# A change to a kernel

A Trainium2 kernel in raw Bass. Each change is traced through the code before it is run; then its result is given, and at the end why.

## The inputs

From the reference program:

~~~python
kernel_name = 'mk_conv_preact_d4_conv_nhwc768_r4_c496a2'
~~~

The reference program's inputs, by name, type and shape:

~~~text
x: float32 [16, 14, 14, 192]
L0_conv_Wx: float32 [576, 192]
L0_conv_bx: float32 [576]
L0_conv_Wh: float32 [576, 192]
L0_conv_bh: float32 [576]
L0_conv_Wp: float32 [192, 192]
L1_conv_qkv_w: float32 [192, 576]
L1_conv_qkv_b: float32 [576]
L1_conv_proj_w: float32 [192, 192]
L1_conv_proj_b: float32 [192]
L1_conv_rel_pos_h: float32 [31, 16]
L1_conv_rel_pos_w: float32 [31, 16]
L2_conv_gate_w: float32 [8, 192]
L2_conv_fc1_w: float32 [8, 512, 192]
L2_conv_fc1_b: float32 [8, 512]
L2_conv_fc2_w: float32 [8, 192, 512]
L2_conv_fc2_b: float32 [8, 192]
L2_conv_w1_w: float32 [512, 192]
L2_conv_w1_b: float32 [512]
L2_conv_w3_w: float32 [512, 192]
L2_conv_w3_b: float32 [512]
L2_conv_w2_w: float32 [192, 512]
L2_conv_w2_b: float32 [192]
L3_conv_qkv_w: float32 [576, 192]
L3_conv_qkv_b: float32 [576]
L3_conv_proj_w: float32 [192, 192]
L3_conv_proj_b: float32 [192]
L3_conv_rel_pos_h: float32 [27, 16]
L3_conv_rel_pos_w: float32 [27, 16]
~~~

## The kernel

This version passes the check below. Parts that the changes do not touch are left out, as marked.

~~~python
import numpy as np
import concourse.bass as bass
from concourse import mybir
from contextlib import ExitStack
f32, f32r = mybir.dt.float32, mybir.dt.float32r
bf16, fp16 = mybir.dt.bfloat16, mybir.dt.float16
ALU = mybir.AluOpType
ACT = mybir.ActivationFunctionType
AXIS = mybir.AxisListType
B, H, W, C = 16, 14, 14, 192
T = H * W
N = B * T
CP, CB = 96, 2
HEADS, HD = 12, 16
PAIRS = HEADS // 2
# ... lines 16 to 18 left out
TB = 2 * T
NT = N // TB
TH = T // 2
# ... lines 22 to 37 left out
    def ps(self, name, banks=1):
        return self.stack.enter_context(self.nc.psum_tensor(f"{self.tag}_{name}", [128, banks, 512], f32))
    def sem(self, name):
        self.sems.append(self.nc.alloc_semaphore(f"{self.tag}_{name}"))
        return self.sems[-1]
class GroupNorm:
    CHUNK = 4
    def __init__(self, s, x, xh, xl, place=None, in_psum=None, moments=None, taken=None, avg=None, loads=True):
        self.x, self.xh, self.xl, self.moments = x, xh, xl, moments
# ... lines 47 to 57 left out
        self.taken, self.avg_here = taken, avg is not None
# ... lines 59 to 93 left out
    def load_x(self, sp, x_dram, chunks=None):
# ... lines 95 to 154 left out
    def low(self, eng, b, k):
        cols = slice(b * T, (b + 1) * T)
# ... lines 157 to 205 left out
        self.moments, self.stats, self.widths = moments, stats, widths
# ... lines 207 to 216 left out
def split(eng, whole, high, low, high_ready, low_ready, count):
    eng.tensor_copy(high, whole).then_inc(high_ready, 1)
    eng.wait_ge(high_ready, count + 1)
    eng.tensor_tensor(low, whole, high.bitcast(f32), ALU.subtract).then_inc(low_ready, 1)
# ... lines 221 to 223 left out
        last = pe.matmul(out, w(k), x(k), start=start and n == 0, stop=stop and n == len(terms) - 1)
    return last
def gru_inputs(nc, x_in, group_avg, x_sb, xh, xl, wx_dram, gates_in, cand_in, ahead):
    ROWS_X = CP + 2
    with Scope(nc, "gi") as s:
# ... lines 229 to 232 left out
        ps = s.ps("ps", 4)
        in_psum = s.ps("xn", 2)
# ... lines 235 to 237 left out
        loaded, wh_ready, wl_ready, row_ready = s.sem("loaded"), s.sem("wh_ready"), s.sem("wl_ready"), s.sem("ones_rows")
# ... lines 239 to 318 left out
def gru(nc, gates_in, cand_in, state, w, bhn, ident32, wo_dram, wo, ahead):
    with Scope(nc, "gru") as s:
# ... lines 321 to 349 left out
        with nc.Block() as block:
# ... lines 351 to 480 left out
            def _(act):
                act.wait_ge(scale_ready, 2)
                act.activation(wp[:, 0], w[:, 0], ACT.Copy, scale=scale[:, 0:1]).then_inc(first_high, 1)
                act.activation(wp[:, 2], w[:, 1], ACT.Copy, scale=scale[:, 0:1]).then_inc(second_high, 1)
# ... lines 485 to 492 left out
def gru_out(nc, state, wo, x_sb, x_dram, stored, moments, w_raw, w_parts, xh):
    PARTS = 3
    with Scope(nc, "go") as s:
        sh, sl = s.sb("sh", [128, PARTS, 2, TB], f32r), s.sb("sl", [128, PARTS, 2, TB], f32r)
        padded = s.sem("padded")
        taken = Moments(s, moments, s.sb("stats", [128, CB, B, 6]), (CP, CP))
        ps = s.ps("ps", 4)
        high, low, summed, added = (s.sem(n) for n in ("high", "low", "summed", "added"))
# ... lines 501 to 506 left out
        with nc.Block() as block:
# ... lines 508 to 513 left out
            def _(act):
                for n in range(NT):
                    if n >= PARTS:
                        act.wait_ge(summed, 2 * (n - PARTS) + 2)
                        act.wait_ge(low, n - PARTS + 1)
                    act.activation(part(sh, n), whole(n), ACT.Copy).then_inc(high, 1)
                    if n == 3:
                        act.activation(wh[:, :, :, :], w_raw[0][:, :, :, :], ACT.Copy).then_inc(w_high, 1)
                    if n == 5:
                        act.activation(wvh[:, :, :], w_raw[1][:, :, :], ACT.Copy).then_inc(w_high, 1)
            @block.tensor
            def _(pe):
                for n in range(NT):
                    pe.wait_ge(low, n + 1)
# ... lines 528 to 534 left out
            def _(pool):
                for n in range(NT):
# ... lines 537 to 539 left out
                    pool.tensor_tensor(part(sl, n), whole(n), part(sh, n).bitcast(f32), ALU.subtract).then_inc(low, 1)
# ... lines 541 to 544 left out
            def _(dve):
# ... lines 546 to 548 left out
                for n in range(NT):
# ... lines 550 to 554 left out
                    if n >= 1:
                        taken.tile(dve, lambda k, cols: x_sb[:, k, cols], n - 1, added)
                taken.tile(dve, lambda k, cols: x_sb[:, k, cols], NT - 1, added)
def gru_layer(nc, ins, x_in, y_out, x_sb, x_stored, moments, ahead):
    with Scope(nc, "l0") as s:
        arena = Arena(nc, s, "l0_arena", AT_AVG + CP)
# ... lines 561 to 568 left out
        with Scope(nc, "l0s") as s2:
            state = s2.sb("state", [128, T + 1, 2, B])
            wo = [s2.sb(n, [128, 2, CB, CP], f32r) for n in ("wo_high", "wo_low")]
# ... lines 572 to 575 left out
HALVES = 2 * B
# ... lines 577 to 592 left out
    def place(self, at, *shape, dt=f32):
        self.count += 1
        return self.nc.alloc_sbuf_tensor_at(f"{self.name}_{self.count}", [128, *shape], dt, offset=self.base + 4 * at)
QUADS = HEADS // 4
ROWS = 104
Q_ROWS, REL_ROWS = 0, 48
AT_REL = 4 * N
AT_W = AT_REL + 2 * 28 * 56
AT_WO = AT_W + 2 * (QUADS * CB * 128 + CB * C)
AT_Q = AT_WO + 2 * QUADS * C
# ... lines 603 to 612 stand in the diff
        self.base = -(-nc.sbuf_base // 32) * 32
    def place(self, at, *shape, dt=f32):
        self.count += 1
        return self.nc.alloc_sbuf_tensor_at(f"{self.tag}_ahead_{self.count}", [128, *shape], dt, offset=self.base + 4 * at)
    def weights(self):
        at, parts = AT_W, []
        for dims in ((QUADS, CB, 128), (CB, C), (QUADS, CB, CP)):
            for part in range(2):
                parts.append(self.place(at, *dims, dt=f32r))
                at += int(np.prod(dims))
        return parts
def attention_layer(nc, tag, ins, x_in, y_out, qk_dram, rel_dram, sums_dram, rec_dram, given=None, kept=None, extra=(), taken=None, ahead=None, x_here=None, x_stored=None):
# ... lines 625 to 648 stand in the diff
            w_raw.append(arena.place(at, *dims))
# ... lines 650 to 656 stand in the diff
            at += (3 if part else 2) * QUADS * TB
        hn, oh, ol = tail
        spread = arena.place(at, N, dt=f32r)[:2 * HEADS]
        rh, rl = arena.place(AT_REL, 28, 56, dt=f32r), arena.place(AT_REL + 28 * 56, 28, 56, dt=f32r)
        at = AT_W
        w_split = []
        for dims in ((QUADS, CB, 128), (CB, C), (QUADS, CB, CP)):
            if dims == (QUADS, CB, CP):
                at = AT_WO
            for part in range(2):
                w_split.append(arena.place(at, *dims, dt=f32r))
                at += int(np.prod(dims))
# ... lines 669 to 675 stand in the diff
        pick = s.sb("pick", [2 * HEADS, QUADS, 128], f32r)
        sums = s.sb("sums", [TH, 32])
        rec_parts = s.sb("rec_parts", [TH, 2, 32], f32r)
# ... lines 679 to 702 stand in the diff
        spread_summed, hn_ready, oh_ready, ol_ready, y_summed, added, stored = (
            s.sem(n) for n in "spread_summed hn_ready oh_ready ol_ready y_summed added stored".split())
        def qk_of(quad):
# ... lines 706 to 712 stand in the diff
                return tile.rearrange("p (b h w) -> p h b w", b=B, h=H)[:, n:n + 2, :, :]
            return tile.rearrange("p (b h w) -> p w b h", b=B, h=H)[:, n:n + 2, :, :]
        def rel_bank(r):
# ... lines 716 to 729 stand in the diff
                rel(j)
                if j % 4 == 3:
                    item(NT + j // 4)
        def last_order(item, value):
            for n in range(2 * NT - 3):
                item(NT + 3 + n)
                if n < 8:
                    for i in range(EARLY_V + 2 * n, EARLY_V + 2 * n + 2):
                        value(i)
        with nc.Block() as block:
            @block.sync
            def _(sp):
# ... lines 742 to 768 left out
                def store_qk(quad, half, terms=range(5)):
                    sp.wait_ge(item_low, NT * quad + 4 * half + 4)
                    cols = slice(half * N // 2, (half + 1) * N // 2)
                    for n in terms:
                        rows, term, part = ((slice(0, 128), 0, 0), (slice(0, 64), 1, 1), (slice(64, 128), 1, 0),
                                            (slice(0, 64), 2, 0), (slice(64, 128), 2, 1))[n]
                        sp.dma_start(qk_dram[quad, rows, term, cols].bitcast(f32), qk_of(quad)[rows, part, cols].bitcast(f32)).then_inc(qk_stored[quad], 16)
                def store_rel(quad, which):
                    sp.wait_ge(rel_low, REL * quad + 7 * which + 7)
                    for part in range(2):
                        sp.dma_start(rel_dram[quad, :, 2 * part + which, :].bitcast(f32),
                                     rel_tile(REL * quad + 7 * which)[64 * part:64 * part + 56, :].bitcast(f32)).then_inc(rel_stored, 16)
                def load(p, part, piece):
                    quad, at = divmod(p, 2)
                    cols = slice(part * EACH * T, (part + 1) * EACH * T)
                    if piece == 0:
                        if p == 0:
                            sp.wait_ge(filled, 2)
                        else:
                            sp.wait_ge(t_summed, B * (p - 1) + EACH * (part + 1))
                        sp.wait_ge(qk_stored[quad], 160)
                    if piece == (0 if p == 0 else 2):
                        sp.wait_ge(rel_stored, 64 * (quad + 1))
                    if p == 0 and piece == 2:
                        sp.wait_ge(q_padded, 1)
                    qk = qk_dram[quad].rearrange("(a g h r) c n -> a g r c h n", a=2, g=2, h=2)[:, at].rearrange("a r c h n -> a (r c) h n")
                    rel = rel_dram[quad].rearrange("(g h r) c n -> g r c h n", g=2, h=2)[at].rearrange("r c h n -> (r c) h n")
# ... lines 796 to 809 stand in the diff
                def store_reciprocals(h):
                    p, half = divmod(h, 2)
                    sp.wait_ge(rec_low, h + 1)
                    sp.dma_start(rec_dram[half, :, 2 * p:2 * p + 2, :].rearrange("a h (c n) -> (h c) a n", n=32).bitcast(f32),
                                 rec_parts[:, :, :].bitcast(f32)).then_inc(rec_stored, 16)
                def load_spread(half):
                    sp.wait_ge(rec_stored, 16 * (2 * PAIRS - 1 + half))
                    cols = slice(half * N // 2, (half + 1) * N // 2)
                    sp.dma_start(spread[:, cols].bitcast(f32), rec_dram[half].rearrange("a h n -> (a h) n").bitcast(f32)).then_inc(spread_in[half], 16)
                def main_step(i):
# ... lines 820 to 827 left out
                    if i - 1 in rel_of_step and rel_of_step[i - 1] % 7 == 6:
                        quad, j = divmod(rel_of_step[i - 1], REL)
                        store_rel(quad, j // 7)
                    n = (i - 2 * B - REL_STEPS[-1] - 2) // 4
                    if i == 2 * B + REL_STEPS[-1] + 2 + 4 * n and 0 <= n < NT:
                        if n == 0:
                            sp.wait_ge(rel_summed, QUADS * REL)
# ... lines 835 to 843 stand in the diff
                        store_reciprocals((i - 21) // 8)
                for half in range(2):
                    store_qk(0, half)
# ... lines 847 to 850 left out
                for part in range(PARTS):
                    for piece in range(LOADS):
                        load(0, part, piece)
                for half in range(2):
                    store_qk(1, half)
# ... lines 856 to 861 stand in the diff
                store_reciprocals(2 * PAIRS - 1)
                load_spread(1)
# ... lines 864 to 872 left out
            def _(pool):
                if padded is None:
                    pool.memset(xh[CP:, :, :].bitcast(f32), 0.0).then_inc(pad_ready, 1)
                    pool.wait_ge(pad_ready, 1)
                    pool.memset(xh[CP:CP + 1, 0, :].bitcast(f32), 1.0).then_inc(row_ready, 1)
                    pool.wait_ge(row_ready, 1)
                pool.wait_ge(const_in, 16)
                for head in range(2):
                    pool.tensor_copy(k[:, head, :].rearrange("p (b t) -> p b t", b=B),
                                     sel.rearrange("p (b t) -> p b t", b=1).to_broadcast([128, B, T])).then_inc(filled, 1)
                pool.wait_ge(rel_in, 32 if len(w_ahead) < 6 else 16)
                split(pool, w_raw[2][:, :, :], rh[:, :, :], rl[:, :, :], rh_ready, rl_ready, 0)
                if len(w_ahead) < 6:
# ... lines 886 to 896 stand in the diff
                def split_reciprocals(h):
                    pool.wait_ge(rec_ready, h + 1)
                    if h:
                        pool.wait_ge(rec_stored, 16 * h)
                    pool.tensor_copy(rec_parts[:, 0, :], sums[:, :]).then_inc(rec_high, 1)
                    pool.wait_ge(rec_high, h + 1)
# ... lines 903 to 919 stand in the diff
                    split_reciprocals(h)
                for n in range(NT):
# ... lines 922 to 926 left out
            def _(pe):
                def item(c):
                    quad, n = divmod(c, NT)
# ... lines 930 to 939 left out
                def value(i):
                    if i >= 2:
                        pe.wait_ge(v_ready, i - 1)
# ... lines 943 to 948 left out
                    last.then_inc(v_summed, 1)
                def rel(r):
                    quad, j = divmod(r, REL)
# ... lines 952 to 956 left out
                    high, low = (qk_of(quad)[:, part, :].rearrange("p (b h w) -> p h w b", b=B, h=H) for part in range(2))
# ... lines 958 to 966 left out
                def logits_by_query(g):
                    p, b = divmod(g, B)
                    if b % EACH == 0:
                        pe.wait_ge(quarter_in[b // EACH], 16 * LOADS * (p + 1))
                    if g >= 1:
                        pe.wait_ge(max_ready, g)
                    keys = slice(b * T, (b + 1) * T)
# ... lines 974 to 979 left out
                def logits_by_key(g):
                    b = g % B
                    if g >= 2:
                        pe.wait_ge(p_ready, g - 1)
                    queries = slice(b * T, (b + 1) * T)
                    both = unit[:TH, :].rearrange("p (a t) -> p a t", a=1).to_broadcast([TH, 2, TH])
                    for head in range(2):
                        bank = ps[:TH, T_BANK + 2 * (g % 2) + head, :TB]
                        for half in range(2):
                            keys = slice(b * T + half * TH, b * T + (half + 1) * TH)
                            pe.matmul(bank[:, half * T:half * T + T], k[:, head, keys], q[:, head, queries],
                                      start=half == 0, stop=False, skip_group_check=True)
                    pe.wait_ge(max_ready, g + 1)
                    for head in range(2):
                        bank = ps[:TH, T_BANK + 2 * (g % 2) + head, :TB].rearrange("p (k t) -> p k t", k=2)
                        for half in range(2):
                            n = 2 * head + half
                            last = pe.matmul(bank[:, :, half * TH:(half + 1) * TH], mt[:TH, g % 2, n:n + 1].to_broadcast([TH, TH]), both,
# ... lines 998 to 1017 stand in the diff
                else:
                    norm.tensor_given(pe, mean_sums, var_sums, source_sums)
# ... lines 1020 to 1022 left out
                if padded is None:
                    pe.wait_ge(row_ready, 1)
# ... lines 1025 to 1033 left out
                pe.wait_ge(item_low, QUADS * NT)
                pe.wait_ge(v_ready, 2 * B)
                pe.wait_ge(rel_low, REL)
                pe.wait_ge(ones_ready, 2)
                pe.wait_ge(ident_ready, 1)
                for i in range(IMAGES + LAG):
                    if i < IMAGES:
# ... lines 1041 to 1050 stand in the diff
                def spread_tile(n):
                    if n % (NT // 2) == 0:
                        pe.wait_ge(spread_in[n // (NT // 2)], 16)
                    if n >= 1:
                        pe.wait_ge(hn_ready, QUADS * n)
                    for c in range(QUADS):
# ... lines 1057 to 1060 left out
                for n in range(NT):
# ... lines 1062 to 1066 left out
                    for m in range(CB):
                        product3(pe, ps[:CP, 4 + 2 * (n % 2) + m, :TB], lambda c: woh[:, c, m, :], lambda c: wol[:, c, m, :],
                                 lambda c: oh[:, n % 3, c, :], lambda c: ol[:, n % 3, c, :], blocks=QUADS).then_inc(y_summed, 1)
            @block.scalar
            def _(act):
                def item(c):
                    quad, n = divmod(c, NT)
# ... lines 1074 to 1079 left out
                    if c == 2 * NT:
                        act.wait_ge(rel_summed, REL)
                        act.wait_ge(qk_stored[0], 160)
                    if c == 0:
                        act.wait_ge(weights_in, 16 if w_ahead else 48)
                    act.wait_ge(item_summed, c + 1)
# ... lines 1086 to 1092 stand in the diff
                        if x_stored is not None:
                            act.wait_ge(x_stored, 16 * NT)
                    if r >= REL and r % 7 == 0 and r > REL:
                        act.wait_ge(rel_stored, 32 * (r // 7))
                    act.wait_ge(rel_summed, r + 1)
                    act.activation(rel_out(r, 0), rel_sums(r), ACT.Copy).then_inc(rel_high, 1)
# ... lines 1099 to 1103 left out
                def constants():
                    act.wait_ge(const_in, 16)
                    act.activation(unit[:TH, :], ident[:TH, :], ACT.Copy).then_inc(ident_ready, 1)
                    act.wait_ge(pick_in, 16)
                    act.activation(pick[:, :, :], pick_raw[:, :, :], ACT.Copy).then_inc(pick_ready, 1)
                if ahead is None:
                    constants()
                norm.scalar(act, var_sums, lambda n: first_items(n - 1) if n >= 1 else None)
                first_items(NT - 1)
                if ahead is not None:
# ... lines 1114 to 1142 stand in the diff
                    act.wait_ge(hn_ready, QUADS * n + QUADS)
                    if n >= 3:
                        act.wait_ge(y_summed, 2 * n - 4)
                    act.activation(oh[:, n % 3, :, :], hn[:, n % 2, :, :], ACT.Copy).then_inc(oh_ready, 1)
            @block.vector
            def _(dve):
                def item(c):
                    quad, n = divmod(c, NT)
# ... lines 1151 to 1155 left out
                    tile = qk_of(quad)
                    cols = slice(n * TB, (n + 1) * TB)
                    dve.scalar_tensor_tensor(tile[:, 1, cols], ps[:, c % 4, :TB], signs[:, 0:1], tile[:, 0, cols].bitcast(f32),
                                             ALU.mult, ALU.subtract).then_inc(item_low, 1)
# ... lines 1160 to 1175 stand in the diff
                if given is None:
                    norm.statistics(dve, mean_sums)
                else:
                    norm.spread_of_groups(dve, mean_sums, source_sums)
                if not w_ahead:
                    dve.wait_ge(weights_in, 48)
                    split(dve, w_raw[0][:, :, :, :], wh[:, :, :, :], wl[:, :, :, :], w_high, w_low, 0)
                    split(dve, w_raw[1][:, :, :], wvh[:, :, :], wvl[:, :, :], wv_high, wv_low, 0)
                norm.normalize(dve, alone=True, between=lambda b: item(b // 2 - 2) if b >= 4 and b % 2 == 0 and b < B else None)
                item(NT - 2)
                item(NT - 1)
# ... lines 1187 to 1198 stand in the diff
                        if i >= 2:
# ... lines 1200 to 1219 stand in the diff
                        dve.tensor_tensor(hn[:, n % 2, c, :], ps[:, c, :TB], o_quad[c][:, n * TB:(n + 1) * TB], ALU.mult).then_inc(hn_ready, 1)
                divide(0)
# ... lines 1222 to 1237 left out
def route(nc, ins, x_dram, arena, rows_dram, logits, ident, packed, w13, w2s, wh, wl, w2h, w2l, moments, averages, choices):
    CHUNK, SLOTS = 4, 4
# ... lines 1240 to 1243 left out
    with Scope(nc, "ro") as s:
# ... lines 1245 to 1250 left out
        ps = s.ps("ps", 4)
# ... lines 1252 to 1255 left out
        eps_ready, mean_ready, mean_copied, dev_ready, dev2, spread_ready, var_ready = (
            s.sem(n) for n in "eps_ready mean_ready mean_copied dev_ready dev2 spread_ready var_ready".split())
        std_ready, rstd_ready, shift_ready, xn_ready, xh_ready = (
            s.sem(n) for n in "std_ready rstd_ready shift_ready xn_ready xh_ready".split())
        la_ready, lb_ready, gate_ready, const_ready = (s.sem(n) for n in "la_ready lb_ready gate_ready const_ready".split())
        turned, even_rows, odd_rows = (s.sem(n) for n in "turned even_rows odd_rows".split())
        choices_in = s.sem("choices_in")
        ahead_in, high_ready, low_ready = s.sem("ahead_in"), s.sem("high_ready"), s.sem("low_ready")
        stored = [s.sem(f"stored{n}") for n in range(SLOTS)]
# ... lines 1265 to 1269 left out
        with nc.Block() as block:
            @block.sync
            def _(sp):
# ... lines 1273 to 1281 left out
                for i in range(HALVES):
# ... lines 1283 to 1286 left out
                    sp.dma_start(rows_dram[i * TH:(i + 1) * TH].rearrange("t (k c) -> t k c", k=2),
                                 rows[:TH, i % SLOTS, :, :]).then_inc(stored[i % SLOTS], 16)
# ... lines 1289 to 1291 left out
                for slot in range(SLOTS):
                    sp.wait_ge(stored[slot], 16 * HALVES // SLOTS)
# ... lines 1294 to 1315 left out
            def _(pe):
                pe.matmul(source_sums, avg[:, :], moments[:CP, :, :, 0], start=True, stop=True).then_inc(source_ready, 1)
# ... lines 1318 to 1327 left out
                for i in range(HALVES):
# ... lines 1329 to 1342 left out
                    pe.matmul(out[:, 144:280], part(b, LB)[:64, tok], rl[:, :], start=False, stop=True, skip_group_check=True).then_inc(turned, 1)
            @block.scalar
            def _(act):
# ... lines 1346 to 1350 left out
                for b in range(B + 2):
                    if b == 9:
                        act.wait_ge(ahead_in, 32)
                        act.activation(wh[:, :, :, :], w13[:, :, :, :], ACT.Copy).then_inc(high_ready, 1)
                    if b == 11:
                        act.activation(w2h[:, :, :], w2s[:, :, :], ACT.Copy).then_inc(high_ready, 1)
# ... lines 1357 to 1362 left out
                    if b >= 2:
                        i = 2 * (b - 2)
                        act.wait_ge(turned, i + 1)
                        if i >= SLOTS:
                            act.wait_ge(stored[i % SLOTS], 16 * (i // SLOTS))
                        act.activation(logits[:TH, i, :], ps[:TH, i % 4, 128:152], ACT.Copy).then_inc(even_rows, 1)
                        act.activation(rows[:TH, i % SLOTS, :, :], ps[:TH, i % 4, :304].rearrange("p (k c) -> p k c", k=2)[:, :, :128],
                                       ACT.Copy).then_inc(even_rows, 1)
            @block.vector
            def _(dve):
# ... lines 1373 to 1376 left out
                dve.tensor_tensor(dev[:, :, :], moments[:CP, :, :, 0], mean_s[:, :, :], ALU.subtract).then_inc(dev_ready, 1)
# ... lines 1378 to 1380 left out
                dve.tensor_tensor(spread[:, :, :], spread[:, :, :], moments[:CP, :, :, 1], ALU.add).then_inc(spread_ready, 1)
# ... lines 1382 to 1401 left out
                for b in range(B + 3):
# ... lines 1403 to 1416 left out
                    if b >= 3:
# ... lines 1418 to 1420 left out
                        if i >= SLOTS:
                            dve.wait_ge(stored[i % SLOTS], 16 * (i // SLOTS))
# ... lines 1423 to 1431 left out
def mixture(nc, ins, x_dram, y_dram, arena, rows_dram, picked_dram, logits, ident, packed, wh, wl, w2h, w2l, moments, ahead, choices):
    GATHERS, OUTS, LAG = 6, 4, 5
# ... lines 1434 to 1441 left out
    at = AT_SHARED
# ... lines 1443 to 1456 left out
    with Scope(nc, "mx") as s:
# ... lines 1458 to 1472 left out
        over_steps, before = s.sb("over_steps", [128, E, 25]), s.sb("before", [128, E, E])
        slot, block_no, lane = (s.sb(n, [128, 2, HALVES]) for n in "slot block_no lane".split())
# ... lines 1475 to 1477 left out
        at = 0
        cut = []
# ... lines 1480 to 1483 left out
        ps = s.ps("ps", 8)
# ... lines 1485 to 1507 left out
        with nc.Block() as block:
# ... lines 1509 to 1612 left out
            def _(pe):
# ... lines 1614 to 1681 left out
                def weigh(b, e):
# ... lines 1683 to 1686 left out
                    def w(f):
                        halves = experts[:, bass.ds(e, 1), LOW0:].rearrange("p a (h x) -> p (a h) x", h=2)
# ... lines 1689 to 1809 left out
            def _(dve):
# ... lines 1811 to 1850 left out
                def allot():
# ... lines 1852 to 1869 left out
                    dve.scalar_tensor_tensor(lane[:TH, :, :].rearrange("p k i -> p (k i)"), block_no[:TH, :, :].rearrange("p k i -> p (k i)"),
                                             -float(LANES), slot[:TH, :, :].rearrange("p k i -> p (k i)"), ALU.mult, ALU.add).then_inc(slots_ready, 1)
# ... lines 1872 to 1944 left out
                def low(b):
# ... lines 1946 to 1991 left out
        arena = Arena(nc, s, "l2_arena", ARENA)
# ... lines 1993 to 2000 left out
def build(nc, ins, out):
# ... lines 2002 to 2004 left out
    def halves(x):
        return x.rearrange("(k p) n -> p k n", k=CB)
    with Scope(nc, "to") as s:
        moments, x_stored = s.sb("moments", [128, 2, B, 2]), s.sem("x_stored")
# ... lines 2009 to 2016 left out
        later = dict(weights=third.weights(), avg=dict(avg=third.place(AT_AVG, 2, 2, 128), avg_out=third.place(AT_AVG + 512, 2, CB, CP)))
# ... lines 2018 to 2028 left out
    for head in range(HEADS):
        pick[[head, HEADS + head], head // 4, head % 4] = 1.0
    return np.ascontiguousarray(np.concatenate([sel, ident], 1)), pick.reshape(2 * HEADS, QUADS, 128)
def lay_out_attention(tag, wqkv, bqkv, wo, bo, rel_h, rel_w):
# ... lines 2033 to 2035 left out
    wqk[:CP] = rows.transpose(1, 3, 0, 2, 4, 5).reshape(CP, QUADS, CB, 128)
    wqk[CP, :, 0] = bqkv[:2 * C].reshape(2, QUADS, 4, HD).transpose(1, 0, 2, 3).reshape(QUADS, 128)
    o["_wqk"] = wqk
    wv = np.zeros((128, CB, C), np.float32)
    wv[:CP] = wqkv[:, 2 * C:].reshape(CB, CP, C).transpose(1, 0, 2)
    wv[CP, 0] = bqkv[2 * C:]
    o["_wv"] = wv
    r = np.zeros((2, 4, HD, H + W, 4, H), np.float32)
    for n in range(H):
        for a, table in ((0, rel_h), (H, rel_w)):
# ... lines 2046 to 2052 stand in the diff
    o["_small"][:, CB] = np.repeat(np.array([1.0, HD ** -0.5], np.float32), 64)
    return {tag + k: v for k, v in o.items()}
def channels(a):
    a = np.asarray(a)
    return np.ascontiguousarray(np.moveaxis(a.reshape(*a.shape[:-1], CB, CP), (-1, -2), (0, 1)))
def twice(a):
    return np.stack([a[..., :128], np.concatenate([a[..., 128:], a[..., 128:]], -1)], -2)
def lay_out_experts(a):
# ... lines 2061 to 2079 left out
    row = np.arange(128)[:, None]
# ... lines 2081 to 2126 left out
~~~

## The check

Each version is built for the chip and then run in the instruction-level simulator with its race detector on. The run must end, and the outputs must be finite and agree with the reference within bounds. A version can fail by a data race, a semaphore race, a deadlock, NaN or inf, wrong values, a read of memory that it has not written, or a refusal by the build. The simulator fills memory that was never written with NaN and refuses most reads of bytes that still belong to an earlier tile. The race detector takes semaphore waits and drains, with what follows from them, as order. Queue order serves between TensorE's matmuls and transposes, except in the row-tile case below; on another engine it does not order a compute instruction's write after an earlier compute instruction's read, whatever the distance. It also counts as data races, when nothing orders them, two engines on one PSUM bank and 32-partition quadrant, reads included; two matmuls from different row tiles of one tiling mode into one bank and quadrant; and two Pool instructions in which different Q7 cores both read or both write the same 16 partitions, the cores being counted from each operand's start partition. A wait on an engine's compute instruction covers its earlier compute instructions. Most reads of SBUF or PSUM bytes last written under another tensor's name are refused, padding included.

## Change 1, to the kernel above

~~~diff
--- before.py
+++ after.py
@@ -603,10 +603,11 @@
 AT_K, AT_V = AT_Q + 2 * N, AT_Q + 4 * N
 AT_AVG = AT_V + 1728
 AT_AVERAGES = 8192
-AT_QKA = AT_V + 2 * B * C
+VW = HEADS * (HD + 1)
+AT_QKA = AT_V + 2 * B * VW + 16
 AT_QKB = AT_QKA + 2 * N
 AT_VS = AT_QKB + 2 * N
-ATTENTION = AT_VS + 2 * B * 2 * 33
+ATTENTION = AT_VS + T + TH
 class Ahead:
     def __init__(self, nc, tag):
         self.nc, self.tag, self.count = nc, tag, 0
@@ -625,24 +626,25 @@
     IMAGES = PAIRS * B
     LAG = 4
     REL = 14
-    REL_STEPS = (1, 2, 3, 4, 5, 6, 7, 11, 12, 13, 14, 15, 16, 17)
+    REL_STEPS = (1, 2, 3, 4, 5, 6, 7, 8, 10, 12, 14, 16, 18, 20)
     S_BANK, R_BANK, T_BANK, O_BANK = 0, 2, 3, 7
     REL0_BANK, V_BANK = 4, 6
     EARLY_V = 16
-    LOADS, SLOTS, LOWS = 3, 3, 3
+    LOADS, SLOTS = 3, 6
     PARTS = 4
     EACH = B // PARTS
     with Scope(nc, tag) as s:
         arena = Arena(nc, s, f"{tag}_arena", ATTENTION)
         padded = ahead.get("xh") if ahead else None
         xh, xl = arena.place(0, CB, N, dt=f32r) if padded is None else padded, arena.place(2 * N, CB, N, dt=f32r)
-        ph, p32, pl = arena.place(0, 4, 2, TB, dt=f32r), arena.place(N, 2, 2, TB), [arena.place(at, 2, TB, dt=f32r) for at in (N + 4 * TB, N + 6 * TB, AT_W + SLOTS * TB)]
-        rel_tiles = arena.place(2 * N, N, dt=f32r)
+        probs = [arena.place(at, 2, TB) for at in (0, 2 * TB, 4 * TB, 6 * TB, AT_W, AT_W + 2 * TB)]
+        rel_tiles = [arena.place(at, N, dt=f32r) for at in (2 * N, N)]
         o_quad = [arena.place(at, N) for at in (3 * N, AT_QKB, AT_QKB + N)]
         x_raw, q = arena.place(AT_Q, CB, N) if x_here is None else x_here, arena.place(AT_Q, 2, N, dt=f32r)
         rel_h0, rel_w0 = arena.place(AT_Q, N, dt=f32r), arena.place(AT_Q + N, N, dt=f32r)
         k = arena.place(AT_K, 2, N, dt=f32r)
-        v = arena.place(AT_V, 2 * B, C)
+        v_flat = arena.place(AT_V, 2 * B * VW + 16)
+        v = v_flat[:, :2 * B * VW].rearrange("p (i h d) -> p i h d", i=2 * B, h=HEADS)
         qk_a, qk_b = arena.place(AT_QKA, 2, N, dt=f32r), arena.place(AT_QKB, 2, N, dt=f32r)
         w_raw, at = [], AT_QKB
         for dims in ((QUADS, CB, 128), (CB, C), (28, 56), (QUADS, CB, CP)):
@@ -650,7 +652,6 @@
             at += int(np.prod(dims))
         pick_raw = arena.place(at, QUADS, 128)[:2 * HEADS]
         xy = arena.place(AT_QKA, CB, N)
-        ring = arena.place(AT_W, SLOTS, TB)[:2]
         at, tail = AT_Q, []
         for part in range(3):
             tail.append(arena.place(at, 3 if part else 2, QUADS, TB, dt=f32r if part else f32))
@@ -669,7 +670,6 @@
         w_ahead = ahead["weights"] if ahead else []
         w_split[:len(w_ahead)] = w_ahead
         wh, wl, wvh, wvl, woh, wol = w_split
-        vs = arena.place(AT_VS, B, 2, 66, dt=f32r)
         const, small = arena.place(AT_VS, T + TH), s.sb("small", [128, CB + 1])
         sel, ident = const[:, :T], const[:, T:]
         bias, signs = small[:CP, :CB], small[:, CB:]
@@ -679,24 +679,24 @@
         mt, unit = s.sb("mt", [128, 2, 4], f32r), s.sb("unit", [128, TH], f32r)
         ps = s.ps("ps", 8)
         norm = GroupNorm(s, lambda block, cols: x_raw[:CP, block, cols], xh, xl,
-                         place=v[:, EARLY_V:, :].rearrange("p i c -> p (i c)"), in_psum=ps[:, REL0_BANK:REL0_BANK + 2, :], moments=given, taken=taken,
+                         place=v_flat[:, EARLY_V * VW:], in_psum=ps[:, REL0_BANK:REL0_BANK + 2, :], moments=given, taken=taken,
                          avg=ahead["avg"] if ahead else None, loads=x_here is None)
         mean_sums, var_sums, source_sums = ps[:CP, 0, :CB * B], ps[:CP, 1, :CB * B], ps[:, 2, :2 * B]
         if kept is not None:
             tile_stats = arena.place(AT_V, CB, B, 6)
             new_moments = Moments(s, kept, tile_stats, (CP, CP))
-        ident_ready, q_padded, ph_padded, pl_padded, pad_ready, row_ready = s.sem("ident_ready"), s.sem("q_padded"), s.sem("ph_padded"), s.sem("pl_padded"), s.sem("pad_ready"), s.sem("row_ready")
+        ident_ready, q_padded, pad_ready, row_ready = s.sem("ident_ready"), s.sem("q_padded"), s.sem("pad_ready"), s.sem("row_ready")
         pick_in, filled, weights_in, rel_in, const_in, x_in_again = s.sem("pick_in"), s.sem("filled"), s.sem("weights_in"), s.sem("rel_in"), s.sem("const_in"), s.sem("x_in_again")
         w_high, w_low, wv_high, wv_low, wo_high, wo_low, rh_ready, rl_ready = (
             s.sem(n) for n in "w_high w_low wv_high wv_low wo_high wo_low rh_ready rl_ready".split())
         item_summed, item_high, item_low = s.sem("item_summed"), s.sem("item_high"), s.sem("item_low")
         rel_summed, rel_high, rel_low = s.sem("rel_summed"), s.sem("rel_high"), s.sem("rel_low")
-        v_summed, v_ready, vs_zero, ones_ready, vh_ready, vl_ready = (s.sem(n) for n in "v_summed v_ready vs_zero ones_ready vh_ready vl_ready".split())
+        v_summed, v_ready, ones_ready = (s.sem(n) for n in "v_summed v_ready ones_ready".split())
         qk_stored, rel_stored = [s.sem(f"qk{n}_stored") for n in range(QUADS)], s.sem("rel_stored")
         quarter_in = [s.sem(f"quarter{n}_in") for n in range(PARTS)]
         s_summed, max_ready = s.sem("s_summed"), s.sem("max_ready")
-        t_summed, p_high, p_ready, pl_ready = (s.sem(n) for n in "t_summed p_high p_ready pl_ready".split())
-        o_summed, o_kept, sums_kept, sums_free = s.sem("o_summed"), s.sem("o_kept"), s.sem("sums_kept"), [s.sem(f"sums{n}_free") for n in range(SLOTS)]
+        t_summed, p_ready = s.sem("t_summed"), s.sem("p_ready")
+        o_summed, even_kept, odd_kept, sums_stored = (s.sem(n) for n in "o_summed even_kept odd_kept sums_stored".split())
         extra_in = s.sem("extra_in")
         sums_in, rec_stored, spread_in = s.sem("sums_in"), s.sem("rec_stored"), [s.sem("first_spread_in"), s.sem("second_spread_in")]
         rec_ready, rec_high, rec_low, pick_ready = (s.sem(n) for n in "rec_ready rec_high rec_low pick_ready".split())
@@ -706,7 +706,7 @@
             return (qk_a, qk_b, qk_a)[quad]
         def rel_tile(r):
             quad, j = divmod(r, REL)
-            return (rel_h0, rel_w0)[j // 7] if quad == 0 else rel_tiles
+            return (rel_h0, rel_w0)[j // 7] if quad == 0 else rel_tiles[j // 7]
         def rel_out(r, low):
             tile, n = rel_tile(r)[low:low + 56, :], 2 * (r % 7)
             if r % REL < 7:
@@ -716,14 +716,10 @@
             return REL0_BANK + r % 2 if r < REL else R_BANK
         def rel_sums(r):
             return ps[:56, rel_bank(r), :448].rearrange("p (u b w) -> p u b w", u=2, b=B)
-        def values_of(n, head):
-            halves = slice(8 * (n % 4), 8 * (n % 4) + 8)
-            at = 2 * HD * (n // 4) + HD * head
-            return v[:TH, halves, at:at + HD]
-        def value_parts(n, head, low):
-            slots = slice(n % 2 * 8, n % 2 * 8 + 8)
-            at = 32 * head + HD * low
-            return vs[:TH, slots, head, at:at + HD]
+        def kept_rows(g):
+            p, b = divmod(g, B)
+            row = 64 * (p % 2)
+            return o_quad[p // 2][row:row + 64, b * T:(b + 1) * T]
         rel_of_step = {2 * B * quad + at: REL * (quad + 1) + j for quad in range(QUADS - 1) for j, at in enumerate(REL_STEPS)}
         def first_order(rel, item):
             for j in range(REL):
@@ -796,14 +792,16 @@
                     dst, row, src = ((q, Q_ROWS, qk[0]), (k, Q_ROWS, qk[1]), (q, REL_ROWS, rel))[piece]
                     rows = src.shape[0]
                     sp.dma_start(dst[row:row + rows, :, cols].bitcast(f32), src[:, :, cols].bitcast(f32)).then_inc(quarter_in[part], 16)
-                def store_sums(g):
-                    p, b = divmod(g, B)
-                    sp.wait_ge(sums_kept, g + 1)
-                    slot, col = g // 2 % SLOTS, (b - 1) % (B // 2) * T
-                    sp.dma_start(sums_dram[p, b // (B // 2), :, col:col + TB], ring[:, slot, :]).then_inc(sums_free[slot], 16)
+                def store_sums(h):
+                    p, half = divmod(h, 2)
+                    sp.wait_ge(even_kept, 4 * (h + 1))
+                    sp.wait_ge(odd_kept, 4 * (h + 1))
+                    cols = slice(half * N // 2, (half + 1) * N // 2)
+                    for head in range(2):
+                        row = 64 * (p % 2) + 32 * head + HD
+                        sp.dma_start(sums_dram[p, half, head:head + 1, :], o_quad[p // 2][row:row + 1, cols]).then_inc(sums_stored, 16)
                 def load_sums(h):
-                    for slot in range(SLOTS):
-                        sp.wait_ge(sums_free[slot], 16 * ((B // 4 * (h + 1) - slot + SLOTS - 1) // SLOTS))
+                    sp.wait_ge(sums_stored, 32 * (h + 1))
                     if h:
                         sp.wait_ge(rec_low, h)
                     sp.dma_start(sums[:, :], sums_dram[h // 2, h % 2].rearrange("h (c n) -> (h c) n", n=32)).then_inc(sums_in, 16)
@@ -835,9 +833,8 @@
                             sp.wait_ge(qk_stored[2], 160)
                         cols = slice(n * TB, (n + 1) * TB)
                         sp.dma_start(xy[:CP, :, cols], x_in[:, :, cols]).then_inc(x_in_again, 16)
-                    g = i - LAG - 1
-                    if g >= 0 and g % 2 == 1:
-                        store_sums(g)
+                    if i >= 12 and i % 8 == 4:
+                        store_sums((i - 12) // 8)
                     if i >= 14 and i % 8 == 6:
                         load_sums((i - 14) // 8)
                     if i >= 21 and i % 8 == 5:
@@ -856,6 +853,7 @@
                 for i in range(IMAGES + LAG + 1):
                     main_step(i)
                 store_reciprocals(2 * PAIRS - 2)
+                store_sums(2 * PAIRS - 1)
                 load_sums(2 * PAIRS - 1)
                 sp.wait_ge(t_summed, IMAGES)
                 load_spread(0)
@@ -886,11 +884,6 @@
                     split(pool, w_raw[3][:, :, :, :], woh[:, :, :, :], wol[:, :, :, :], wo_high, wo_low, 0)
                     pool.wait_ge(wo_low, 1)
                 pool.wait_ge(ident_ready, 1)
-                pool.memset(vs[:, :, :, :].bitcast(f32), 0.0).then_inc(vs_zero, 1)
-                pool.wait_ge(vs_zero, 1)
-                for head in range(2):
-                    pool.memset(vs[:, :, head, 64 + head:65 + head].bitcast(f32), 1.0).then_inc(ones_ready, 1)
-                pool.wait_ge(ones_ready, 2)
                 pool.wait_ge(rel_stored, 64)
                 pool.memset(q[CP:, :, :].bitcast(f32), 0.0).then_inc(q_padded, 1)
                 pool.wait_ge(q_padded, 1)
@@ -903,17 +896,9 @@
                     pool.tensor_tensor(rec_parts[:, 1, :], sums[:, :], rec_parts[:, 0, :].bitcast(f32), ALU.subtract).then_inc(rec_low, 1)
                 pool.wait_ge(item_summed, QUADS * NT)
                 pool.wait_ge(v_ready, 2 * B)
-                pool.memset(ph[CP:, :, :, :].bitcast(f32), 0.0).then_inc(ph_padded, 1)
-                pool.wait_ge(ph_padded, 1)
-                for low in pl:
-                    pool.memset(low[CP:, :, :].bitcast(f32), 0.0).then_inc(pl_padded, 1)
-                pool.wait_ge(pl_padded, LOWS)
+                pool.memset(v[:TH, :, :, HD:], 1.0).then_inc(ones_ready, 1)
+                pool.memset(v_flat[:TH, 2 * B * VW:], 0.0).then_inc(ones_ready, 1)
                 for g in range(IMAGES):
-                    pool.wait_ge(p_ready, g + 1)
-                    if g >= LOWS:
-                        pool.wait_ge(o_summed, g - LOWS + 1)
-                    pool.tensor_tensor(pl[g % LOWS][:TH, :, :], p32[:TH, g % 2, :, :], ph[:TH, g % 4, :, :].bitcast(f32),
-                                       ALU.subtract).then_inc(pl_ready, 1)
                     if g >= 17 and g % 8 == 1:
                         split_reciprocals((g - 17) // 8)
                 for h in range((IMAGES - 17 + 7) // 8, 2 * PAIRS):
@@ -998,20 +983,19 @@
                                              start=False, stop=half == 1, skip_group_check=True)
                     last.then_inc(t_summed, 1)
                 def weigh_values(g):
-                    b = g % B
-                    pe.wait_ge(pl_ready, g + 1)
-                    if b % 4 == 0:
-                        pe.wait_ge(vl_ready, 2 * (g // 4) + 2)
-                    if g >= 1:
-                        pe.wait_ge(o_kept, g)
-                        pe.wait_ge(sums_kept, g)
-                    out = ps[:66, O_BANK, :T]
-                    for head in range(2):
-                        for keys in range(2):
-                            cols = slice(keys * T, keys * T + T)
-                            values = vs[:, 2 * (g % 8) + keys, head, :]
-                            pe.matmul(out, values, ph[:, g % 4, head, cols], start=head == 0 and keys == 0, stop=False)
-                            last = pe.matmul(out, values, pl[g % LOWS][:, head, cols], start=False, stop=head == 1 and keys == 1)
+                    p, b = divmod(g, B)
+                    pe.wait_ge(p_ready, g + 2)
+                    if g >= 2:
+                        pe.wait_ge(even_kept, g // 2)
+                        pe.wait_ge(odd_kept, g // 2)
+                    for keys in range(2):
+                        for odd in range(2):
+                            for head in range(2):
+                                row = 64 * odd + 32 * head
+                                place = (2 * (b + odd) + keys) * VW + (2 * p + head) * (HD + 1)
+                                last = pe.matmul(ps[row:row + 32, O_BANK, :T], v_flat[:TH, place:place + 32],
+                                                 probs[(g + odd) % SLOTS][:TH, head, keys * T:keys * T + T],
+                                                 start=keys == 0, stop=keys == 1, skip_group_check=True)
                     last.then_inc(o_summed, 1)
                 if given is None:
                     norm.tensor(pe, mean_sums, var_sums)
@@ -1041,10 +1025,10 @@
                         logits_by_query(i)
                     if i in rel_of_step:
                         rel(rel_of_step[i])
+                    if i > LAG and (i - LAG) % 2 == 1:
+                        weigh_values(i - LAG - 1)
                     if 1 <= i <= IMAGES:
                         logits_by_key(i - 1)
-                    if i >= LAG:
-                        weigh_values(i - LAG)
                 if len(w_ahead) < 6:
                     pe.wait_ge(wo_low, 1)
                 pe.wait_ge(pick_ready, 1)
@@ -1086,7 +1070,7 @@
                     act.activation(qk_of(quad)[:, 0, n * TB:(n + 1) * TB], ps[:, c % 4, :TB], ACT.Copy, scale=signs[:, 0:1]).then_inc(item_high, 1)
                 def value(i):
                     act.wait_ge(v_summed, i + 1)
-                    act.activation(v[:TH, i, :], ps[:TH, V_BANK + i % 2, :C], ACT.Copy).then_inc(v_ready, 1)
+                    act.activation(v[:TH, i, :, :HD], ps[:TH, V_BANK + i % 2, :C].rearrange("p (h d) -> p h d", h=HEADS), ACT.Copy).then_inc(v_ready, 1)
                 def rel(r):
                     if r == 0:
                         norm.await_images(act, B)
@@ -1114,29 +1098,21 @@
                     constants()
                 first_order(rel, item)
                 last_order(item, value)
-                def round_values(n, head):
-                    act.activation(value_parts(n, head, 0), values_of(n, head), ACT.Copy).then_inc(vh_ready, 1)
-                act.wait_ge(ones_ready, 2)
-                for n in range(2):
-                    for head in range(2):
-                        round_values(n, head)
-                for i in range(IMAGES + 2):
-                    if i >= 2:
-                        g = i - 2
+                def keep_even(g):
+                    act.wait_ge(o_summed, g // 2 + 1)
+                    if g == 2 * B:
+                        act.wait_ge(qk_stored[1], 160)
+                    act.activation(kept_rows(g), ps[:64, O_BANK, :T], ACT.Copy).then_inc(even_kept, 1)
+                for i in range(IMAGES + LAG):
+                    if 1 <= i <= IMAGES:
+                        g = i - 1
                         act.wait_ge(t_summed, g + 1)
-                        if g >= 4:
-                            act.wait_ge(o_summed, g - 3)
-                        if g == 0:
-                            act.wait_ge(ph_padded, 1)
+                        if g >= SLOTS:
+                            act.wait_ge(o_summed, (g - SLOTS) // 2 + 1)
                         banks = ps[:TH, T_BANK + 2 * (g % 2):T_BANK + 2 * (g % 2) + 2, :TB]
-                        act.activation(ph[:TH, g % 4, :, :], banks, ACT.Exp).then_inc(p_high, 1)
-                        if g >= 2:
-                            act.wait_ge(pl_ready, g - 1)
-                        act.activation(p32[:TH, g % 2, :, :], banks, ACT.Exp).then_inc(p_ready, 1)
-                        n = g // 4 + 1
-                        if g >= 6 and n < IMAGES // 4 and g % 4 in (2, 3):
-                            act.wait_ge(o_summed, 4 * n - 4)
-                            round_values(n, g % 4 - 2)
+                        act.activation(probs[g % SLOTS][:TH, :, :], banks, ACT.Exp).then_inc(p_ready, 1)
+                    if i > LAG and (i - LAG) % 2 == 1:
+                        keep_even(i - LAG - 1)
                     if i in rel_of_step:
                         rel(rel_of_step[i])
                 for n in range(NT):
@@ -1160,16 +1136,11 @@
                 def rel(r):
                     dve.wait_ge(rel_high, r + 1)
                     dve.tensor_tensor(rel_out(r, 64), rel_sums(r), rel_out(r, 0).bitcast(f32), ALU.subtract).then_inc(rel_low, 1)
-                def keep_products(g):
-                    p, b = divmod(g, B)
-                    slot, row = g // 2 % SLOTS, 64 * (p % 2)
-                    dve.wait_ge(o_summed, g + 1)
-                    if g == 2 * B:
+                def keep_odd(g):
+                    dve.wait_ge(o_summed, g // 2 + 1)
+                    if g == 2 * B + 1:
                         dve.wait_ge(qk_stored[1], 160)
-                    dve.tensor_copy(o_quad[p // 2][row:row + 64, b * T:(b + 1) * T], ps[:64, O_BANK, :T]).then_inc(o_kept, 1)
-                    if b % 2 == 0 and g >= 2 * SLOTS:
-                        dve.wait_ge(sums_free[slot], 16 * (g // (2 * SLOTS)))
-                    dve.tensor_copy(ring[:, slot, b % 2 * T:b % 2 * T + T], ps[64:66, O_BANK, :T]).then_inc(sums_kept, 1)
+                    dve.tensor_copy(kept_rows(g), ps[64:128, O_BANK, :T]).then_inc(odd_kept, 1)
                 def reciprocals(h):
                     dve.wait_ge(sums_in, 16 * (h + 1))
                     dve.reciprocal(sums[:, :], sums[:, :]).then_inc(rec_ready, 1)
@@ -1187,12 +1158,6 @@
                 norm.await_images(dve, B)
                 first_order(rel, item)
                 last_order(item, lambda i: None)
-                def lower_values(n, head):
-                    dve.wait_ge(vh_ready, 2 * n + head + 1)
-                    dve.tensor_tensor(value_parts(n, head, 1), values_of(n, head), value_parts(n, head, 0).bitcast(f32), ALU.subtract).then_inc(vl_ready, 1)
-                for n in range(2):
-                    for head in range(2):
-                        lower_values(n, head)
                 for i in range(IMAGES + LAG):
                     if i < IMAGES:
                         dve.wait_ge(s_summed, i + 1)
@@ -1200,20 +1165,18 @@
                             dve.wait_ge(t_summed, i - 1)
                         dve.tensor_reduce(mt[:TH, i % 2, :], ps[:TH, S_BANK:S_BANK + 2, :TB].rearrange("p c (h k) -> p c h k", h=2),
                                           AXIS.X, ALU.max, negate=True).then_inc(max_ready, 1)
-                    n = i // 4
-                    if 8 <= i < IMAGES and i % 4 in (2, 3):
-                        lower_values(n, i % 4 - 2)
-                    if i >= LAG:
-                        keep_products(i - LAG)
                     if i in rel_of_step:
                         rel(rel_of_step[i])
+                    if i > LAG and (i - LAG) % 2 == 1:
+                        keep_odd(i - LAG)
                     if i >= 17 and i % 8 == 1:
                         reciprocals((i - 17) // 8)
                 reciprocals(2 * PAIRS - 1)
                 def divide(n):
                     dve.wait_ge(spread_summed, n + 1)
                     if n == 0:
-                        dve.wait_ge(o_kept, IMAGES)
+                        dve.wait_ge(even_kept, IMAGES // 2)
+                        dve.wait_ge(odd_kept, IMAGES // 2)
                     if n >= 2:
                         dve.wait_ge(ol_ready, n - 1)
                     for c in range(QUADS):
@@ -2046,7 +2009,8 @@
             for head in range(4):
                 r[0, head, :, a + n, head, :] = table[n:n + H][::-1].T
     o["_rel"] = r.reshape(128, H + W, 4 * H)
-    w = np.broadcast_to(wo.reshape(QUADS, 4, 1, HD, C), (QUADS, 4, 2, HD, C))
+    w = np.zeros((QUADS, 4, 2, HD, C), np.float32)
+    w[:, :, 0] = wo.reshape(QUADS, 4, HD, C)
     o["_wo"] = np.ascontiguousarray(w.reshape(QUADS, 128, CB, CP).transpose(1, 0, 2, 3))
     o["_small"] = np.zeros((128, CB + 1), np.float32)
     o["_small"][:CP, :CB] = bo.reshape(CB, CP).T
~~~

### Trace

1. The hunks in order.
- Layout: `VW`, `AT_QKA`, `ATTENTION`.
- `REL_STEPS` and `SLOTS`; `probs` replaces `ph`/`p32`/`pl`; there are two `rel_tiles`; `v_flat` holds 17 columns per head; `ring` and `vs` go.
- Semaphores: `even_kept`, `odd_kept` and `sums_stored` replace `o_kept`, `sums_kept` and `sums_free`; the high/low ones go.
- SP: `store_sums(h)` reads `o_quad` rows, the `load_sums` wait changes, the `main_step` trigger changes, and a `store_sums` is added after the loop.
- Pool: paddings and the low part go; memsets of ones and pad are added.
- PE: `weigh_values` handles two images in four column tiles of `O_BANK`.
- ACT: one `Exp`, plus `keep_even`. DVE: `keep_odd`. Host: half of the `_wo` rows become zero.

2. Space. `QUADS` is 3 and N is 3136. `AT_W` = 15680, `AT_WO` = 17984, `AT_Q` = 19136, `AT_V` = 31680. `AT_QKA` = 31680 + 6528 + 16 = 38224, `AT_QKB` = 44496, `AT_VS` = 50768. `ATTENTION` = 51062 words, 204248 bytes. The old value was 52480 words, 209920 bytes, so the arena shrinks.

3. Do `probs` collide with `rel_tiles`? The first four slots fill 0..3136 = N exactly. `rel_tiles` take 2N..3N and N..2N, and `o_quad[0]` takes 3N..4N. Slots 4 and 5 fill 15680..17248, below `AT_WO`. The `xh`, `xl`, `wh`, `wl` and `wvh` bytes there were read by PE items and values, and ACT has waited on `item_summed` for each item and on `v_summed` for each value. This is disjoint and ordered.

4. Stationary slices. `place` for b=0, keys=0, p=0, head=0 is 0, so columns 0..31 are read: head 0, its one, and part of head 1. The last is 31·204 + 11·17 = 6511, ending at 6543 of 6544. Value columns come from ACT, column `HD` and the 16 pad words from Pool. PE waits `v_ready` 32 and `ones_ready` 2 before the main loop. The name is the same, since `v` is a view of `v_flat`.

5. PSUM flags. Rows 0, 32, 64 and 96 each get two matmuls, with start at keys=0 and stop at keys=1. Does one start erase another head's sum? The Trainium skill's PSUM page says the bits are cleared per bank and 32-partition quadrant, and each group has its own quadrant. No clash. K=98 from partition 0 in all of them, so there is a single row tile.

6. `O_BANK` readers. ACT reads `ps[:64]`, DVE `ps[64:128]`: different quadrants. PE at g≥2 waits `even_kept` and `odd_kept` at g//2; for g=2 that is 1 each. Both readers wait `o_summed` g//2+1. 64-row copies at start 64 into row 0 or 64 have one input. Clean.

7. Slot reuse. ACT g=6 waits `o_summed` 1, raised at PE i=5 by `weigh_values(0)`, which needs `p_ready` 2 from ACT i=2. At the end, PE i=99 runs g=94 and needs `p_ready` 96, given at ACT i=96. PE `logits_by_key(g)` still waits `p_ready` g-1 for its T banks. No cycle, and the last counts are 48 in each kept semaphore.

8. Values. Row 16 of each 32-row block holds the sum; rows 17..31 hold finite products of the next head's columns. `_wo` is zero for those rows, and `_wo` row order is 32·head + 16·part + d, matching `kept_rows`. `probs` and `v` are plain fp32, so no low part is needed. Arithmetic is sound.

9. Relative terms. r=21 now runs at step 8. ACT waits `rel_stored` 96, given by `store_rel(1, 0)` in `main_step(8)` after j=6 at step 7. The last term of quad 1 is at step 20, stored in `main_step(21)`. Loads for p=2 wait `rel_stored` 128 at piece 2, and which step issues them lies in the omitted lines. That position cannot be settled here.

10. Overwritten `o_quad[1]`: g=32 on ACT and g=33 on DVE both wait `qk_stored[1]` 160. ACT and DVE have passed quad 1's relative terms by step 20. Closed.

11. `store_sums` count. The trigger is `if i >= 12 and i % 8 == 4: store_sums((i - 12) // 8)`. i=12 gives h=0, needing 4 of each kept semaphore (images up to 7, kept by i=11). i=52 gives h=5. The loop is `range(IMAGES + LAG + 1)` = range(101), so i runs to 100. 100 % 8 is 4, and (100 - 12)//8 = 11. So h=11 is stored inside the loop.

12. Could `main_step(100)` be cut short by omitted lines? The old code relied on `g = i - LAG - 1` = 95 at this very i, at the same place, so the statement is reached.

13. After the loop: `store_reciprocals(2 * PAIRS - 2)` then `store_sums(2 * PAIRS - 1)`, which is `store_sums(11)` again. Both issue two DMAs onto `sums_dram[5, 1, head]`, the same bytes. What orders the second pair after the first? `even_kept` 48 and `odd_kept` 48 are already met. `store_reciprocals(10)` waits `rec_low` 11, which follows from `load_sums(10)`, not from the first store of h=11. No wait on `sums_stored` lies between. The Trainium skill's DMA page says two DMAs on one queue are not ordered and only the completion semaphore orders them. Two writes of the same DRAM bytes stay unordered on every schedule.

14. The following `load_sums(11)` waits `sums_stored` 384, whereas thirteen store pairs bring 416. The last 32 increments can fill the count before the first pair lands, and the load can read while the duplicates write. The same fault therefore also gives a read against write race and an ambiguous wait. The equal data hides it from the values, not from the detector.

15. Weighing. Steps 2 to 8 and 10 hold and step 9 stays partly unseen. The certain fault is the doubled `store_sums(11)`, met when the second pair is issued, ahead of the ambiguous wait in `load_sums(11)`. The forecast is a data race in DRAM on `sums_dram`, with a semaphore race as runner-up.

Verdict before the run: it fails with a data race (chance of passing: 8 in 100).

### Result

The version failed with a data race.

~~~text
RaceCondition: Single-core race (core 0)
WRITE(sums) without proper synchronization with prior op WRITE(sums) that updates l1_sums_stored to 368, but this WRITE only waited on l1_sums_stored >= 352. Both are SDMA packets (numbered per (queue, engine) ring, over the whole run, in the order their producers registered them): prior is packets on HWDGE queue of SP (qSPDynamicHW) engines 0 (#196 on engine 0); current is packets on HWDGE queue of SP (qSPDynamicHW) engines 0 (#199 on engine 0): same ring (engine 0), but no packet from #196 up to (not including) #199 carries DMB or WB, and a bit on the later packet itself orders nothing befor [cut]
Prior Instruction I-21486 :  SP DMACopy wait:S[l1_odd_kept]>=48 out=[dt.float32@sums_set+34496:[[1568, 1], [1, 1568]]] in=[dt.float32@l1_arena_12_21131_set+252448:[[3136, 1], [1, 1568]]] queue=qSPDynamicHW mode=Copy oob_is_err=True cce_op=AluOpType.bypass single_packet=False ant_dge_precooked=True  update:S[l1_sums_stored]+=16
Current Instruction I-21492 :  SP DMACopy wait:S[l1_odd_kept]>=48 out=[dt.float32@sums_set+34496:[[1568, 1], [1, 1568]]] in=[dt.float32@l1_arena_12_21131_set+252448:[[3136, 1], [1, 1568]]] queue=qSPDynamicHW mode=Copy oob_is_err=True cce_op=AluOpType.bypass single_packet=False ant_dge_precooked=True  update:S[l1_sums_stored]+=16
~~~

## Trying a fix

Step 13 found this fault. Both DMACopies, I-21486 and I-21492, write `sums` at 34496 = 22·1568, head 0 of h=11. The first raises `l1_sums_stored` to 368; the second waited only for 352. The call of `store_sums(2 * PAIRS - 1)` after the loop is surplus.

~~~diff
--- before.py
+++ after.py
@@ -854,5 +854,4 @@
                     main_step(i)
                 store_reciprocals(2 * PAIRS - 2)
-                store_sums(2 * PAIRS - 1)
                 load_sums(2 * PAIRS - 1)
                 sp.wait_ge(t_summed, IMAGES)
~~~

The loop still issues h=11 at i=100, so twelve calls of two DMAs give 24·16 = 384, exactly what `load_sums(11)` waits for; its read then follows both stores, and no later increment can fill the count. No wait loses its producer. The tail and the later attention layer were perhaps not reached: the zeroed `_wo` rows, the last reciprocals and bank 7 reuse look sound by recount, but a hidden fault there remains the risk. Chance of passing: 88 in 100.

The patched version passed the check.

The run confirms the count of 384 and, in the simulator but not on a chip, the tail and the later attention layer. The patch cures the fault: each half is stored once. It adds no wait and gives up nothing of the change, since h=11 is still stored inside the loop at i=100. The printed code shows no other doubled call.

## Why change 1 failed

The deciding rule, from the message and the Trainium skill's DMA page, is that sharing a ring does not order a later DMA's write after an earlier DMA's write; a wait for the full count of the earlier DMA's completion semaphore does. Before the change, the loop called `store_sums(g)` once for each odd g, the last at i = 100, and no tail call followed.

The two writes carry equal data, but a chip could be harmed (not run). Increments of the duplicates can fill the count that `load_sums(11)` waits for before one head's row has landed, a hazard the same page describes for DMAs that share a semaphore.

The trace in hindsight. The forecast was right, and steps 11 and 13 decided it. Step 14 is false where it says "The equal data hides it from the values": four DMAs after 352 bring 64 increments and the wait needs 32, so the load can pass before a row has landed, as the same step says earlier. The ambiguous wait it names was not reported, and the patched version lacks it. Step 9 left the position of the p = 2 loads to omitted lines; the patched version keeps those lines and passes, so that doubt closes under the checker.

To carry over. When a store is moved to a new trigger inside a loop and a tail call is added after it, compute the index at the loop's last trip and compare the semaphore's total with the final wait.
